# A change to a kernel

A Trainium2 kernel in Tile. Each change is traced through the code before it is run; then its result is given, and at the end why.

## The inputs

From the reference program:

~~~python
kernel_name = 'mk_flamingo_gated_d2_seqx_r4_af06a6'
~~~

The reference program's inputs, by name, type and shape:

~~~text
x: float32 [2, 1024, 256]
ctx_2048: float32 [2, 77, 512]
mask_BxS2_if0: int32 [2, 77]
g_xattn: float32 [2]
g_ffn: float32 [2]
L0_xattn_W_in: float32 [256, 256]
L0_xattn_b_in: float32 [256]
L0_xattn_g_res: float32 [256]
L0_xattn_g_init: float32 [512]
L0_ffn_Wr: float32 [256, 8]
L0_ffn_br: float32 [8]
L0_ffn_W1: float32 [8, 256, 1024]
L0_ffn_b1: float32 [8, 1024]
L0_ffn_W2: float32 [8, 1024, 256]
L0_ffn_b2: float32 [8, 256]
L1_xattn_w_qkv: float32 [768, 256]
L1_xattn_w_proj: float32 [256, 256]
L1_xattn_b_proj: float32 [256]
L1_ffn_gate_w: float32 [32, 256]
L1_ffn_w1: float32 [32, 256, 192]
L1_ffn_w3: float32 [32, 256, 192]
L1_ffn_w2: float32 [32, 192, 256]
L1_ffn_e_bias: float32 [32]
~~~

## The kernel

This version passes the check below. Parts that the changes do not touch are left out, as marked.

~~~python
import math
from contextlib import ExitStack
import numpy as np
import concourse.bacc as bacc
import concourse.bass as bass
import concourse.tile as tile
from concourse import bass_utils, mybir
from concourse.bass import ds
F32 = mybir.dt.float32
F16 = mybir.dt.float16
BF16 = mybir.dt.bfloat16
I32 = mybir.dt.int32
# ... lines 13 to 16 left out
DRAM = bass.MemoryType.DRAM
P = 128
D = 256
S = 1024
T = 2048
NT = T // P
# ... lines 23 to 26 left out
E0, K0, H0 = 8, 2, 1024
E1, K1, I1 = 32, 4, 192
W1N = 8 * I1 + 3 * D
POOL_LO = tuple((e, n) for e in range(2) for n in range(2))
PREP = ((0, 1), (2, 3), (4, 5))
STEPS = (1, 4, 6, 8, 10)
NEXT = {1: 4, 2: 5, 3: 6}
LATE = {1: (6,), 3: (7,)}
STAGE = (4, 5, 6, 7, 5, 6, 7, None)
NS0 = (T * K0 + E0 * (P - 1)) // P
NS1 = (T * K1 + E1 * (P - 1)) // P
BIG = float(1 << 18)
EPS = 1e-5
NH, HD = 16, 16
NKT = S // P + 1
# ... lines 42 to 47 stand in the diff
C_E = C_P + 1
C_EC = C_E + 32
C_BLK = C_EC + 1
C_N = C_BLK + 8
Q_WIN, Q_GR, Q_BIN, Q_GI, Q_BR, Q_G4, Q_EB, Q_BP, Q_WR, Q_GW, Q_B1, Q_N = (
    0, 512, 514, 770, 1026, 1034, 1038, 1070, 1326, 1342, 1406, 1470)
def make_consts():
    c = np.zeros((P, C_N), np.float32)
    i = np.arange(P)
    c[:, C_ID:C_ID + P] = np.eye(P)
    c[:, C_US:C_US + P] = i[:, None] < i[None, :]
# ... lines 59 to 74 left out
def drain(g):
    for _ in g:
        pass
class Chain:
    def __init__(self, gens):
        self.gens = list(gens)
    def add(self, g):
        self.gens.append(g)
    def step(self):
        while self.gens:
            try:
                next(self.gens[0])
                return True
            except StopIteration:
                self.gens.pop(0)
        return False
    def rest(self):
        while self.step():
            pass
class Prog:
    def __init__(self, nc, tc, io, stop=None):
        self.nc, self.tc, self.io, self.stop = nc, tc, io, stop
    def rsqrt(self, pool, v, n):
# ... lines 98 to 103 left out
        for _ in range(3):
# ... lines 105 to 141 left out
    def setup(self, cp):
        nc, io = self.nc, self.io
        self.x = cp.tile([P, NT, D], F32, name="xres")
# ... lines 145 to 167 left out
        tg = cp.tile([P, 4], F32, name="tg")
        nc.scalar.activation(tg[:], par[:, Q_G4:Q_G4 + 4], AF.Tanh)
        self.tg = tg
    def depool_common(self, cp, wp, pp, big):
        nc, cst, par = self.nc, self.cst, self.par
        cx = big[0][:NC2, 0:2048].bitcast(F32).rearrange("p (b d) -> p b d", b=2)
        nc.sync.dma_start(cx, self.io["ctx"].rearrange("b p d -> p b d"))
        tg0 = self.tg[:, 0:1]
        mf = wp.tile([NC2, 2], F32, name="mf")
        nc.vector.tensor_copy(mf[:], self.mi[:])
        pb = pp.tile([NC2, 512], F32, tag="pm", name="pb", bufs=1)
# ... lines 179 to 196 left out
        for b in range(2):
            nc.scalar.activation(big[0][:NC2, 3072 + 512 * b:3584 + 512 * b].bitcast(BF16), cx[:, b, :], AF.Square, accum_out=ss[:NC2, b:b + 1])
# ... lines 199 to 201 left out
        return dict(cx=cx, bi=bi, io_t=io_t, p1=p1, bt=bt, r=r, big=big[1], r3=big[0][:NC2, 3072:3584].bitcast(F32))
    def depool(self, b, C, cp, wp, pp):
        nc, cst, par = self.nc, self.cst, self.par
        tg0 = self.tg[:, 0:1]
# ... lines 206 to 216 left out
        self.oh.append(oh)
        hp = C["big"][:NC2, 3584:4096].bitcast(F32)
        nc.vector.scalar_tensor_tensor(hp, C["cx"][:, b, 0:D], C["r"][:NC2, b:b + 1], par[:NC2, Q_GI:Q_GI + D],
                                       ALU.mult, ALU.mult)
        pd = pp.tile([NC2, 512], F32, tag="pm", name="pd", bufs=1)
# ... lines 222 to 225 left out
        self.dep.append(dep)
# ... lines 227 to 230 left out
    def layer0_stats(self, tiles, wp):
        nc = self.nc
        mv, r = self.stats(wp, [self.x[:, i, :] for i in tiles], 1.0 + EPS, EPS * EPS)
        rt = wp.tile([P, len(tiles)], F32, tag="rt", name="rt", bufs=4)
        nc.vector.tensor_scalar(rt[:], r[:], self.tg[:, 0:1], None, ALU.mult)
        return self.shift_scale(wp, mv, rt[:], len(tiles), "nb0"), rt
# ... lines 237 to 245 left out
        py = pp.tile([P, D], F32, tag="py", name="py")
# ... lines 247 to 252 left out
    def router(self, g, R, wp, pp):
        nc, tc = self.nc, self.tc
        E, K = R["E"], R["K"]
        tiles = list(range(4 * g, 4 * g + 4))
        mv, r = self.stats(wp, [self.x[:, i, :] for i in tiles], 1.0, EPS)
# ... lines 258 to 260 left out
        for j, i in enumerate(tiles):
            xn = wp.tile([P, D], F32, tag="xn2", name="xn2", bufs=R["nxn"])
# ... lines 263 to 266 left out
            pl = R["pay"].tile([P, row_words(K)], I32, tag=R["name"] + "pay", name="pay", bufs=R["npay"])
            ph = pl[:, 0:D].bitcast(F16)
            pay.append(pl)
            nc.scalar.copy(ph[:, 0:D], xn[:])
            R["lo"].tensor_tensor(ph[:, D:2 * D], xn[:], ph[:, 0:D], ALU.subtract)
# ... lines 272 to 280 left out
            yield
        if R["kind"] == "softmax":
            sel = L
            nc.vector.tensor_tensor(L[:], L[:], R["bias"][:, None, :].to_broadcast([P, 4, E]), ALU.add)
        else:
            val = wp.tile([P, 4, E], F32, tag="val", name="val", bufs=R.get("one", 2))
# ... lines 287 to 289 left out
            sel = wp.tile([P, 4, E], F32, tag="sel", name="sel", bufs=R.get("one", 2))
# ... lines 291 to 294 left out
        if R["kind"] == "softmax":
            val = wp.tile([P, 4, E], F32, tag="val", name="val", bufs=R.get("one", 2))
            nc.vector.tensor_tensor(val[:], sel[:], m8[:, :, 0:1].to_broadcast([P, 4, E]), ALU.subtract)
            nc.scalar.activation(val[:], val[:], AF.Exp)
        nc.vector.memset(m8[:, :, K:8], 3.0e38)
# ... lines 300 to 304 left out
        yield
        w = R["mk"].tile([P, 4, E], F32, tag="w", name="w", bufs=4 if R["kind"] == "softmax" else 2)
# ... lines 307 to 310 left out
        nc.vector.tensor_scalar(sm[:], sm[:], R["gate"], None, ALU.mult)
        nc.vector.tensor_tensor(w[:], w[:], sm[:, :, None].to_broadcast([P, 4, E]), ALU.mult)
        yield
        pr = pp.tile([P, 4, E], F32, tag=R["tags"][1], name="pr", bufs=R["tags"][3])
        for j in range(4):
            terms = [(self.us16, mk[:, j, :])] + [(self.on16, mk[:, q, :]) for q in range(j)]
            if g:
                terms.append((self.on16, R["cum"][:]))
            for n, (a, m) in enumerate(terms):
                nc.tensor.matmul(pr[:, j, :], a[:], m, start=(n == 0), stop=(n == len(terms) - 1))
        pv = wp.tile([P, 4, E], F32, tag="pv", name="pv")
        nc.vector.tensor_tensor(pv[:], R["noff"][:, None, :].to_broadcast([P, 4, E]), pr[:], ALU.subtract)
        nc.vector.tensor_tensor(pv[:], pv[:], mk[:], ALU.mult)
# ... lines 324 to 329 left out
        yield
        v8 = wp.tile([P, 4, 8], F32, tag="v8", name="v8")
        for j in range(4):
            nc.vector.max(v8[:, j, :], pv[:, j, :])
        ix = R["mk"].tile([P, 4, K], I32, tag="ix", name="ix")
        nc.vector.tensor_scalar(ix[:], v8[:, :, 0:K], -1.0, BIG, ALU.mult, ALU.add)
        eq = wp.tile([P, 4, K, E], F32, tag="eq", name="eq", bufs=R.get("one", 2))
        nc.vector.tensor_tensor(eq[:], pv[:, :, None, :].to_broadcast([P, 4, K, E]),
                                v8[:, :, 0:K, None].to_broadcast([P, 4, K, E]), ALU.is_equal)
        nc.vector.tensor_tensor(eq[:], eq[:], w[:, :, None, :].to_broadcast([P, 4, K, E]), ALU.mult)
        wk = wp.tile([P, 4, 3, K], F32, tag="wk", name="wk")
        nc.gpsimd.iota(wk[:, :, 2, :], [[P * K, 4], [1, K]], base=4 * g * P * K, channel_multiplier=K,
# ... lines 342 to 344 left out
        yield
        for j in range(4):
            nc.vector.tensor_copy(pay[j][:, D:].bitcast(F32), wk[:, j].rearrange("p a k -> p (a k)"))
            for k in range(K):
# ... lines 349 to 351 left out
                if R["sc"]:
                    tc.declare_no_dep(b.ins, group=R["name"], reason="every row of the table has one writer")
                tc.add_to_no_dep_group(R["name"], b.ins)
                R["sc"].append(b)
            yield
        R["w"].append(w)
    def slot_rows(self, j, R, xg, wp, sc):
        nc = self.nc
        K = R["K"]
        rec = xg[:, D:].bitcast(F32).rearrange("p (a k) -> p a k", a=3)
        eq = wp.tile([P, K], F32, tag="sr_eq", name="sr_eq")
        t = wp.tile([P, 2, K], F32, tag="sr_t", name="sr_t")
# ... lines 364 to 366 left out
        nc.vector.tensor_tensor(t[:], rec[:, 1:3, :], eq[:, None, :].to_broadcast([P, 2, K]), ALU.mult)
# ... lines 368 to 371 left out
    def prefill(self, R, zt, e=None):
        E = R["E"]
        n = row_words(R["K"])
# ... lines 375 to 377 left out
    def tables(self, R, cp, wp, pp):
        nc, cst = self.nc, self.cst
        E, NS = R["E"], R["NS"]
        J = cst[:, C_J:C_J + NS]
# ... lines 382 to 397 left out
        oh = wp.tile([P, NS], F32, tag="t_oh", name="t_oh")
        o2 = wp.tile([P, NS], F32, tag="t_o2", name="t_o2")
# ... lines 400 to 403 left out
        one = self.ones[:E]
        nc.vector.tensor_scalar(lh[:E, 0, :], one, cst[:E, C_EC:C_EC + 1], None, ALU.mult)
        nc.vector.tensor_scalar(lh[:E, 1, :], one, te[:E, 1:2], None, ALU.mult)
        nc.vector.tensor_scalar(lh[:E, 2, :], one, n[:E], None, ALU.mult)
        nc.vector.tensor_copy(lh[:E, 3, :], one)
        ps = pp.tile([P, 4, NS], F32, tag=R["tags"][1], name="ps", bufs=R["tags"][3])
        for q in range(4):
            nc.tensor.matmul(ps[:, q, :], lh[:E, q, :], oh[:E], start=True, stop=True)
        v = wp.tile([P, 4, NS], F32, tag="t_v", name="t_v")
        nc.vector.tensor_copy(v[:], ps[:])
        A, B, N, U = (v[:, q, :] for q in range(4))
        t128 = wp.tile([P, NS], F32, tag="t_t128", name="t_t128")
        w0 = wp.tile([P, NS], F32, tag="t_w0", name="t_w0")
        a = wp.tile([P, NS], F32, tag="t_a", name="t_a")
# ... lines 418 to 424 left out
        row = cp.tile([P, NS], I32, name=R["name"] + "row")
        nc.vector.tensor_copy(row[:], a[:])
        rowp = cp.tile([P, NS], F32, name=R["name"] + "rowp")
        nc.vector.tensor_scalar(rowp[:], a[:], self.pcol, None, ALU.add)
        ex = cp.tile([P, NS], I32, name=R["name"] + "ex")
        nc.vector.tensor_scalar(a[:], A, R["wmul"] / REG, None, ALU.mult)
        nc.vector.tensor_copy(ex[:], a[:])
        lo = wp.tile([P, NS], F32, tag="t_lo", name="t_lo")
        hi = wp.tile([P, NS], F32, tag="t_hi", name="t_hi")
        nc.vector.tensor_tensor(lo[:], t128[:], w0[:], ALU.subtract)
        nc.vector.tensor_tensor(hi[:], N, w0[:], ALU.subtract)
        nc.vector.tensor_scalar(lo[:], lo[:], self.pcol, None, ALU.is_gt)
        nc.vector.tensor_scalar(hi[:], hi[:], self.pcol, None, ALU.is_le)
        nc.vector.tensor_tensor(lo[:], lo[:], hi[:], ALU.max)
        tr = cp.tile([P, NS], F32, name=R["name"] + "tr")
        nc.vector.tensor_scalar(a[:], J, float(P), float(T * R["K"]), ALU.mult, ALU.add)
        nc.vector.tensor_scalar(a[:], a[:], self.pcol, None, ALU.add)
        nc.vector.tensor_tensor(tr[:], a[:], lo[:], ALU.mult)
        R["row"], R["ex"], R["tr"], R["rowp"] = row, ex, tr, rowp
        R["tab"] = []
        for n, t in enumerate(R.get("vals", ())):
# ... lines 446 to 449 left out
            pt = pp.tile([P, NS], F32, tag=R["tags"][1], name="pt_w", bufs=R["tags"][3])
            nc.tensor.matmul(pt[:], tt[:], oh[:E], start=True, stop=True)
            o = cp.tile([P, NS], F32, name=R["name"] + f"tab{n}")
            nc.vector.tensor_copy(o[:], pt[:])
            R["tab"].append(o)
    def w0_load(self, e, W, sp):
        nc, io = self.nc, self.io
        for n, w in enumerate((W["w1"], W["w"])):
            if STAGE[e]:
                t = w[:, STAGE[e], :].bitcast(F32)
            else:
                t = sp.tile([P, 2048], F32, tag="wst", name="wst")[:]
# ... lines 462 to 466 left out
    def w0_prep(self, es, W, pp, tag="pw", bufs=1):
# ... lines 468 to 489 left out
        yield
        for i, e in enumerate(es):
            for n in range(2):
                src = W["wf"].pop((e, n))
                sc = s[:, n * ne + i:n * ne + i + 1]
                if n == 0:
                    v = W["w1"][:, e, :].rearrange("p (s c) -> p s c", s=2)
                    hi, lo = v[:, 0, :], v[:, 1, :]
                else:
                    v = W["w"][:, e, :].rearrange("p (c s d) -> p c s d", c=8, s=2)
                    hi, lo = v[:, :, 0, :], v[:, :, 1, :]
                    src = src.rearrange("p (c d) -> p c d", c=8)
                nc.scalar.activation(hi, src, AF.Identity, scale=sc)
                if (e, n) in POOL_LO:
                    nc.scalar.activation(src, src, AF.Identity, scale=sc)
                    nc.gpsimd.tensor_tensor(lo, src, hi, ALU.subtract)
                else:
                    nc.vector.scalar_tensor_tensor(lo, src, sc, hi, ALU.mult, ALU.subtract)
                yield
            if e in NEXT:
                self.w0_load(NEXT[e], W, None)
    def slot0_load(self, j, R, W, wp, pp):
# ... lines 512 to 514 left out
        xg = wp.tile([P, row_words(R["K"])], I32, tag="xg", name="xg", bufs=3)
# ... lines 516 to 520 left out
        for h, (r, copy) in enumerate(((rs, nc.vector.tensor_copy), (ra, nc.scalar.copy))):
            w = wp.tile([P, 4, 512], F16, tag="w1s", name="w1s", bufs=3)
            copy(w[:], wv[:, ds(r * 4096, 4096)].rearrange("p (a c) -> p a c", a=4)[:, :, 512 * h:512 * h + 512])
            w1.append(w)
# ... lines 525 to 529 left out
        return dict(xg=xg, w1=w1, xt=xt, r=rs)
# ... lines 531 to 562 left out
        py = pp.tile([P, 2, D], F32, tag="py", name="py", bufs=2)
# ... lines 564 to 566 left out
                             start=(m == 0), stop=False)
            nc.tensor.matmul(py[:, 0, :], hl[:, m, :], wflat[:, ds(o, 256)], start=False, stop=(m == 7))
        y = wp.tile([P, D], F32, tag="y", name="y", bufs=2)
        nc.scalar.activation(y[:], py[:, 0, :], AF.Identity, scale=sc)
        nc.vector.scalar_tensor_tensor(y[:], py[:, 1, :], sc, y[:], ALU.mult, ALU.add)
        self.y_out(R, c["ix"], y)
    def y_out(self, R, ix, y):
        nc, tc = self.nc, self.tc
        b = nc.gpsimd.indirect_dma_start(out=R["y"][:], out_offset=bass.IndirectOffsetOnAxis(ap=ix[:, 0:1], axis=0),
                                         in_=y[:], in_offset=None)
        if R["ysc"]:
# ... lines 578 to 590 stand in the diff
        nc.vector.tensor_scalar(wpj[:], wpj[:], self.tg[:, 1:2], None, ALU.mult)
        bp = tp.tile([P, D], F32, name="bproj", bufs=1)
        nc.vector.tensor_scalar(bp[:], par[:, Q_BP:Q_BP + D], self.tg[:, 1:2], None, ALU.mult)
        wf = []
        ss = sp.tile([P, 2], F32, name="wqs", bufs=1)
        hs = sp.tile([P, 2, NH], F32, name="hs", bufs=1)
        for k in range(2):
            t = stage("wqkv")[:, 0:3 * D]
            nc.sync.dma_start(t, io["w_qkvT"][P * k:P * k + P, :])
            nc.vector.tensor_scalar(t[:, 0:D], t[:, 0:D], 0.25, None, ALU.mult)
            sq = stage("wqsq")
            nc.scalar.activation(sq[:, 0:3 * D], t, AF.Square, accum_out=ss[:, k:k + 1])
            nc.vector.tensor_reduce(hs[:, k, :], sq[:, D:2 * D].rearrange("p (h d) -> p h d", h=NH), AX.X, ALU.add)
            wf.append(t)
# ... lines 605 to 607 left out
        for k in range(2):
            nc.tensor.matmul(pt[:, NH:2 * NH], self.ones, hs[:, k, :], start=(k == 0), stop=(k == 1))
# ... lines 610 to 614 left out
        kb = cp.tile([P, NH], F32, name="kb")
        nc.vector.tensor_scalar(kb[:], pt[:, NH:2 * NH], 256.5, None, ALU.mult)
        cs = stage("cs")[:, 0:2 * D].rearrange("p (b d) -> p b d", b=2)
        nc.scalar.activation(cs, cxv[:, :, 0:D], AF.Square)
        cn = sp.tile([P, NH, 2], F32, name="cn", bufs=1)
        nc.vector.tensor_reduce(cn[:].rearrange("p h b -> p b h"), cs.rearrange("p b (h d) -> p b h d", h=NH),
                                AX.X, ALU.add)
        cm = sp.tile([P, NH], F32, name="cm", bufs=1)
        nc.vector.tensor_reduce(cm[:], cn[:], AX.X, ALU.max)
        ct = pp.tile([NH, P], F32, tag=tag, name="ct")
        nc.tensor.transpose(ct[:], cm[:], self.ident)
        ch = sp.tile([NH, 1], F32, name="ch", bufs=1)
        nc.vector.tensor_reduce(ch[:], ct[:], AX.X, ALU.max)
        dg = sp.tile([NH, NH], F32, name="dg", bufs=1)
        nc.vector.tensor_scalar(dg[:], self.ident[:NH, :NH], ch[:], None, ALU.mult)
        cb = pp.tile([P, 512], F32, tag=tag, name="cb")
        nc.tensor.matmul(cb[:, 0:NH], self.ones[:NH], dg[:], start=True, stop=True)
        nc.vector.tensor_tensor(kb[:], kb[:], cb[:, 0:NH], ALU.max)
        return dict(w=w, inv=si, wpj=wpj, bp=bp, kb=kb, V=[], qkh={}, qT={}, kT={}, o={}, cneg=[], qn=[],
                    qkd=dp.tile([2, 4, P, 8, 2, 64], F32, name="qkd"))
    def attn_setup(self, A, cp):
        nc = self.nc
        cx = cp.tile([P, 2, 2 * D], F32, name="cx1")
        nc.sync.dma_start(cx[:NC2], self.io["ctx"].rearrange("b p d -> p b d"))
# ... lines 639 to 645 stand in the diff
            nc.vector.tensor_copy(Vv[:NC2, NKT - 1, :, 0:HD], cx[:NC2, b, D:2 * D].rearrange("p (h d) -> p h d", h=NH))
            A["V"].append((V, Vv))
            A["cneg"].append(cp.tile([P, 8, NH], F32, name=f"cneg{b}"))
# ... lines 649 to 656 stand in the diff
    def attn_qkv(self, b, j, mv, r, A, wp, pp):
        nc = self.nc
        xn = wp.tile([P, D], F32, tag="xna", name="xna")
        nc.vector.tensor_scalar(xn[:], self.x[:, 8 * b + j, :], mv[:, j, 0:1], r[:, j:j + 1], ALU.subtract, ALU.mult)
        xh = wp.tile([P, 2 * D], F16, tag="xha", name="xha")
        nc.vector.tensor_copy(xh[:, 0:D], xn[:])
        nc.vector.tensor_tensor(xh[:, D:2 * D], xn[:], xh[:, 0:D], ALU.subtract)
        yield
        pt = pp.tile([P, 4, P], F16, tag="pa", name="pt_a")
        for q in range(4):
            nc.tensor.transpose(pt[:, q, :], xh[:, P * q:P * q + P], self.idh[:])
        xt = wp.tile([P, 4, P], F16, tag="xta", name="xta")
# ... lines 669 to 682 stand in the diff
                nc.tensor.matmul(pv[:], xt[:, 2 * q + k, :], w[:, k, s, 512:768], start=(n == 0), stop=(n == 5))
                n += 1
        qe = wp.tile([P, 512], F32, tag="qe", name="qe")
        qk = qe[:]
        vo, vi = A["V"][b][1][:, j, :, 0:HD], pv[:].rearrange("p (h d) -> p h d", h=NH)
        if b:
            nc.vector.tensor_scalar(qk, pq[:], inv, None, ALU.mult)
            nc.vector.tensor_scalar(vo, vi, inv, None, ALU.mult)
        else:
            nc.scalar.activation(qk, pq[:], AF.Identity, scale=inv)
            nc.scalar.activation(vo, vi, AF.Identity, scale=inv)
        sq = wp.tile([P, D], F32, tag="sqa", name="sqa", bufs=1)
        nc.gpsimd.tensor_tensor(sq[:], qk[:, 0:D], qk[:, 0:D], ALU.mult)
        nc.vector.tensor_reduce(A["qn"][b][:, j, :], sq[:].rearrange("p (h d) -> p h d", h=NH), AX.X, ALU.add)
# ... lines 697 to 699 left out
        yield
    def attn_bound(self, b, A, wp, pp):
        nc = self.nc
        a = wp.tile([P, 8, NH], F32, tag="ba", name="ba", bufs=1)
        t = wp.tile([P, 8, NH], I32, tag="bt", name="bt", bufs=1)
        nc.vector.tensor_tensor(a[:], A["qn"][b][:], A["kb"][:, None, :].to_broadcast([P, 8, NH]), ALU.mult)
# ... lines 706 to 710 left out
        pt = pp.tile([1, P], F32, tag="pa", name="pt_b")
# ... lines 712 to 717 left out
    def attn_split(self, b, hg, side, A, wp, pp, act=False):
        nc = self.nc
        n = 8 + side
        if side == 0:
            sp, dst = A["qsp"], A["qT"][b, hg]
        else:
            sp, dst = A["ksp"], A["kT"][b, hg]
        r = wp.tile([P, 8, 4, HD], F32, tag="sr", name="sr", bufs=1)
        if (b, hg) not in A["qkh"]:
            t = wp.tile([P, 8, 2, 64], F32, tag="qkh", name="qkh")
            nc.sync.dma_start(t[:], A["qkd"][b, hg])
            A["qkh"][b, hg] = t
        src = A["qkh"][b, hg][:, :, side, :].rearrange("p t (h d) -> p t h d", h=4)
        parts = [(sp[:, 0:8], src, r[:])]
        if side:
            rc = wp.tile([P, 1, 4, HD], F32, tag="src", name="src", bufs=1)
            cs = A["cx"][:NC2, b:b + 1, 64 * hg:64 * hg + 64].rearrange("p t (h d) -> p t h d", h=4)
            parts.append((sp[:NC2, 8:9], cs, rc[:NC2]))
        for v, x, rr in parts:
            nc.vector.tensor_copy(v[:, :, :, 0:16], x)
            nc.vector.tensor_tensor(rr, x, v[:, :, :, 0:16], ALU.subtract)
# ... lines 739 to 752 stand in the diff
            r1 = wp.tile([P, 8, 4], F32, tag="s3c", name="s3c")
            nc.vector.tensor_copy(sp[:, :, :, 96], c)
            nc.vector.tensor_tensor(r1[:], c, sp[:, :, :, 96], ALU.subtract)
            nc.vector.tensor_copy(sp[:, :, :, 97], r1[:])
            nc.vector.tensor_tensor(sp[:, :, :, 98], r1[:], sp[:, :, :, 97], ALU.subtract)
        for t0 in range(0, n, 2):
            m = min(2, n - t0)
            pt = pp.tile([KR, 2, 4, P], BF16, tag="pa", name="pt_h")
            for t in range(m):
                for h in range(4):
                    nc.tensor.transpose(pt[:, t, h, :], sp[:, t0 + t, h, 0:KR], self.idb[:])
            d = dst[:, :, P * t0:P * (t0 + m)].rearrange("p h (t c) -> p t h c", t=m)
            (nc.scalar.copy if act and (t0 // 2) % 2 else nc.vector.tensor_copy)(d, pt[:, 0:m])
            yield
    def attn_tiles(self, b, hg, side, A, ap):
        if side == 0:
            A["qT"][b, hg] = ap.tile([KR, 4, S], BF16, tag="qT", name="qT", bufs=2)
        else:
# ... lines 771 to 779 stand in the diff
            for t in range(8):
                mx = wp.tile([P, 4, 2], F32, tag="mx", name="mx")
                pc = pp.tile([P, 4, NC2], F32, tag="pm", name="pc_m", bufs=1)
                for h in range(4):
                    q = qT[0:96, h, P * t:P * t + P]
                    ps = pp.tile([P, 2, 512], F32, tag="ps", name="ps_m")
                    for c in range(2):
                        nc.tensor.matmul(ps[:, c, :], q, kT[0:96, h, 512 * c:512 * c + 512], start=True, stop=True)
                    nc.vector.tensor_reduce(mx[:, h, 0:1], ps[:].rearrange("p a b -> p (a b)"), AX.X, ALU.max)
                    nc.tensor.matmul(pc[:, h, :], q, kT[0:96, h, S:S + NC2], start=True, stop=True)
# ... lines 790 to 792 left out
                nc.vector.tensor_scalar(A["cneg"][b][:, t, 4 * hg:4 * hg + 4], m[:], -1.0, None, ALU.mult)
    def attn_heads(self, b, hg, qb, A, wp, pp):
        nc = self.nc
        qT, kT, V = A["qT"][b, hg], A["kT"][b, hg], A["V"][b][0]
        q0 = 512 * qb
        acc = pp.tile([P, 512], F32, tag="acc", name="acc", bufs=1)
        prev = None
        for kt in range(NKT + 1):
            cur = []
            if kt < NKT:
                for pr in range(2):
                    ps = pp.tile([P, 2, 512], F32, tag="ps", name="ps")
                    for u in range(2):
                        h = 2 * pr + u
                        nc.tensor.matmul(ps[:, u, :], kT[:, h, P * kt:P * kt + P], qT[:, h, q0:q0 + 512],
                                         start=True, stop=True)
                    pe = wp.tile([P, 2, 512], F32, tag="pexp", name="pexp", bufs=4)
                    nc.scalar.activation(pe[:], ps[:], AF.Exp)
                    cur.append(pe)
            if prev is not None:
                for u in range(4):
                    v = VW * (NH * (kt - 1) + 4 * hg + u)
                    nc.tensor.matmul(acc[32 * u:32 * u + 32, :], V[:, v:v + 32], prev[u // 2][:, u % 2, :],
                                     start=(kt == 1), stop=(kt == NKT))
            prev = cur
            yield
        ot = wp.tile([P, 512], F32, tag="ot", name="ot")
        nc.vector.tensor_copy(ot[:], acc[:])
        pt = pp.tile([P, 4, 4, 32], F32, tag="pa", name="pt_o")
        for t in range(4):
            nc.tensor.transpose(pt[:, t].rearrange("p h d -> p (h d)"), ot[:, P * t:P * t + P], self.ident)
        rc = wp.tile([P, 4, 4], F32, tag="rc", name="rc")
        nc.vector.reciprocal(rc[:], pt[:, :, :, HD])
        o = A["o"][b, qb]
        nc.vector.tensor_tensor(o[:].rearrange("p t (g h d) -> p t g h d", g=4, h=4)[:, :, hg], pt[:, :, :, 0:HD],
                                rc[:, :, :, None].to_broadcast([P, 4, 4, HD]), ALU.mult)
    def attn_out(self, b, qb, t, A, wp, pp):
        nc = self.nc
        x = self.x[:, 8 * b + 4 * qb + t, :]
        o = A["o"][b, qb]
        pt = pp.tile([P, 2, P], F32, tag="pa", name="pt_p")
# ... lines 834 to 837 left out
        py = pp.tile([P, D], F32, tag="pm", name="py_p", bufs=1)
# ... lines 839 to 842 left out
        yield
    def attention(self, R0, dp, W1, route, after):
        nc, tc = self.nc, self.tc
        with ExitStack() as so:
            tp = so.enter_context(tc.tile_pool(name="att", bufs=2, side="right", reuse_waits="tile"))
            pp = so.enter_context(tc.tile_pool(name="atp", bufs=2, space=PSUM, reuse_waits="tile"))
            late = []
            def finish(b, qb, A):
                for t in range(4):
                    yield from self.attn_out(b, qb, t, A, tp, pp)
                if route:
                    yield from route(2 * b + qb, tp, pp)
            with ExitStack() as st:
                self.attn_main(st, R0, dp, W1, tp, pp, finish, late)
            after()
            Chain(late).rest()
    def attn_main(self, st, R0, dp, W1, tp, pp, finish, late):
# ... lines 860 to 870 stand in the diff
            mv, r = self.stats(wp, [self.x[:, 8 * b + j, :] for j in range(8)], 1.0, EPS)
            for j in range(8):
                yield from self.attn_qkv(b, j, mv, r, A, wp, pp)
        def split(b, hg, side, act=False):
# ... lines 875 to 906 stand in the diff
        nc, io = self.nc, self.io
        t = sp.tile([P, 2048], F32, tag="wst", name="wsq")
        for n, src in enumerate(("w1", "w3", "w2")):
            nc.sync.dma_start(t[:, 384 * n:384 * n + 384], io[src][e].rearrange("a b -> (a b)").rearrange("(p c) -> p c", p=P))
        nc.scalar.activation(t[:, 0:768], t[:, 0:768], AF.Square, accum_out=W["ss"][:, 0, e:e + 1])
        nc.scalar.activation(t[:, 768:1152], t[:, 768:1152], AF.Square, accum_out=W["ss"][:, 1, e:e + 1])
    def w1_scales(self, W, cp, pp):
        nc = self.nc
        pt = pp.tile([P, 2 * E1], F32, tag="pa", name="pt_v")
        nc.tensor.matmul(pt[:], self.ones, W["ss"][:].rearrange("p a e -> p (a e)"), start=True, stop=True)
        s, si = self.scale_of(cp, pt[:], 2 * E1)
        _, inv1, f, inv2 = W["vals"]
        nc.vector.tensor_copy(inv1[:], si[:, 0:E1])
        nc.vector.tensor_scalar(f[:], s[:, 0:E1], 2.0 ** -15, None, ALU.mult)
        nc.vector.scalar_tensor_tensor(inv2[:], inv1[:], 2.0 ** 15, inv1[:], ALU.mult, ALU.mult)
        nc.vector.tensor_tensor(inv2[:], inv2[:], si[:, E1:2 * E1], ALU.mult)
        W["s"] = s
    def w1_prep(self, e, W, sp):
        nc, io = self.nc, self.io
        wf = sp.tile([P, 2, 2, I1], F32, tag="v_wf", name="v_wf")
        for n, src in enumerate(("w1", "w3")):
            nc.sync.dma_start(wf[:, :, n, :], io[src][e].rearrange("(k p) i -> p k i", p=P))
        w2 = sp.tile([P, 2, D], F32, tag="v_w2", name="v_w2")
# ... lines 930 to 932 left out
        yield
        wo = sp.tile([P, W1N], F16, tag="v_wo", name="v_wo", bufs=1)
# ... lines 935 to 937 left out
        s1, s2 = W["s"][:, e:e + 1], W["s"][:, E1 + e:E1 + e + 1]
        nc.vector.tensor_scalar(hl[:, :, 0, :], src, s1, None, ALU.mult)
        nc.vector.scalar_tensor_tensor(hl[:, :, 1, :], src, s1, hl[:, :, 0, :], ALU.mult, ALU.subtract)
        yield
        nc.vector.tensor_scalar(h2[:, 0::2, :], w2[:], s2, None, ALU.mult)
        nc.vector.scalar_tensor_tensor(h2[:, 1, :], w2[:, 0, :], s2, h2[:, 0, :], ALU.mult, ALU.subtract)
        nc.vector.scalar_tensor_tensor(h2[64:, 2, :], w2[64:, 1, :], s2[64:], h2[64:, 2, :], ALU.mult, ALU.subtract)
        nc.sync.dma_start(W["wd"][P * e:P * e + P, :], wo[:])
        yield
    def moe1_setup(self, cp):
        nc, R = self.nc, self.R1
        w3 = cp.tile([P, 2, 3, E1], BF16, name="gw3", bufs=1)
        self.split3(cp, [w3[:, :, q, :] for q in range(3)],
                    self.par[:, Q_GW:Q_GW + 2 * E1].rearrange("p (k e) -> p k e", k=2), [P, 2, E1])
        R["w3"] = w3
        R["noff"] = cp.tile([P, E1], F32, name="noff1", bufs=1)
        nc.vector.tensor_scalar(R["noff"][:], self.cst[:, C_E:C_E + E1], -1.0, BIG, ALU.mult, ALU.add)
        R["pay"] = cp
    def slot1_load(self, j, R, W, wp, pp):
        nc = self.nc
        rr = nc.sync.value_load(R["row"][0:1, j:j + 1], min_val=0, max_val=E1 * REG)
        xg = wp.tile([P, row_words(K1)], I32, tag="xg", name="xg", bufs=6)
        nc.sync.dma_start(xg[:], R["xd"][ds(rr, P), :])
        return dict(xg=xg)
# ... lines 962 to 970 left out
    def slot1_up(self, j, c, R, W, wp, pp):
        nc = self.nc
        ne = min(j + 1, E1)
        xt = c["xt"]
        inv1, f, inv2 = (t[:, j:j + 1] for t in R["tab"])
        with self.tc.issue_after(self.pe_last.ins):
            r = nc.tensor.value_load(R["ex"][0:1, j:j + 1], min_val=0, max_val=(ne - 1) * W1N)
# ... lines 978 to 996 left out
    def slot1_aT(self, j, c, wp, pp):
        nc = self.nc
        a = c["a"]
        pt = pp.tile([P, 2, 2, P], F16, tag="pa", name="pt_a", bufs=2)
# ... lines 1001 to 1003 left out
        at = wp.tile([P, 2, 2, P], F16, tag="aT", name="aT")
        nc.vector.tensor_copy(at[:], pt[:])
        c["at"] = at
    def slot1_down(self, j, c, R, W, wp, pp):
        nc = self.nc
        ne = min(j + 1, E1)
        at, r = c["at"], c["r"] + 8 * I1
        wv = W["w"][:, 0:ne, :].rearrange("p e c -> p (e c)")
        py = pp.tile([P, D], F32, tag="py", name="py", bufs=2)
# ... lines 1013 to 1017 left out
    def moe1_weights(self, W):
        nc = self.nc
        W["mp"] = W["st"].enter_context(self.tc.tile_pool(name="m1", bufs=1, reuse_waits="tile"))
        W["w"] = W["mp"].tile([P, E1, W1N], F16, name="w1r")
        for e in range(E1):
            nc.sync.dma_start(W["w"][:, e, :], W["wd"][P * e:P * e + P, :])
    def moe1(self, R, W):
        nc, tc = self.nc, self.tc
        with ExitStack() as st:
            mp = W["mp"]
            pp = st.enter_context(tc.tile_pool(name="m1p", bufs=2, space=PSUM, reuse_waits="tile"))
            R["tags"] = ("pt", "py", 2, 2)
            R["vals"] = W["vals"][1:]
            with ExitStack() as s2:
                self.tables(R, mp, s2.enter_context(tc.tile_pool(name="tab1", bufs=1, side="right", reuse_waits="tile")), pp)
            wp = st.enter_context(tc.tile_pool(name="m1w", bufs=2, side="right", reuse_waits="tile"))
            st.enter_context(tc.manual_schedule(engines={mybir.EngineType.SP}))
            ctx = {}
            for t in range(NS1 + 5):
                if t < NS1:
                    ctx[t] = self.slot1_load(t, R, W, wp, pp)
                if 0 <= t - 1 < NS1:
                    self.slot1_xT(t - 1, ctx[t - 1], wp, pp)
                if 0 <= t - 2 < NS1:
                    self.slot1_up(t - 2, ctx[t - 2], R, W, wp, pp)
                if 0 <= t - 4 < NS1:
                    self.slot1_aT(t - 4, ctx[t - 4], wp, pp)
                if 0 <= t - 5 < NS1:
                    self.slot1_down(t - 5, ctx.pop(t - 5), R, W, wp, pp)
        W["st"].close()
        with ExitStack() as st:
            wp = st.enter_context(tc.tile_pool(name="c1w", bufs=4, reuse_waits="tile"))
            yv = R["y"][0:T * K1, :].rearrange("(i p k) d -> p i k d", p=P, k=K1)
            ov = self.io["out"].rearrange("b (i p) d -> p (b i) d", p=P)
            for i in range(NT):
                yt = wp.tile([P, K1, D], F32, tag="yt", name="yt")
                nc.sync.dma_start(yt[:], yv[:, i])
                nc.vector.tensor_tensor(yt[:, 0:2, :], yt[:, 0:2, :], yt[:, 2:4, :], ALU.add)
                nc.gpsimd.tensor_tensor(yt[:, 0, :], yt[:, 0, :], yt[:, 1, :], ALU.add)
                nc.vector.tensor_tensor(yt[:, 0, :], self.x[:, i, :], yt[:, 0, :], ALU.add)
                nc.scalar.dma_start(ov[:, i, :], yt[:, 0, :])
    def run(self):
        nc, tc, io = self.nc, self.tc, self.io
        with ExitStack() as top:
            cp = top.enter_context(tc.tile_pool(name="cp", bufs=1, reuse_waits="tile"))
            dp = top.enter_context(tc.tile_pool(name="dp", bufs=1, space=DRAM))
# ... lines 1064 to 1070 stand in the diff
            self.R1 = R1
            W1 = dict(wd=dp.tile([P * E1, W1N], F16, name="w1wd"))
            W1["ss"] = cp.tile([P, 2, E1], F32, name="w1ss")
            self.W1 = W1
            W1["vals"] = [None] + [cp.tile([P, E1], F32, name=f"v1_{n}") for n in range(3)]
# ... lines 1076 to 1082 stand in the diff
            W1["st"] = top.enter_context(ExitStack())
            self.attention(R0, dp, W1, lambda g, wp, pp: self.router(g, R1, wp, pp), lambda: self.moe1_weights(W1))
            if self.stop == "x3":
                self.dump()
                return
            self.moe1(R1, W1)
    def dump(self):
        ov = self.io["out"].rearrange("b (i p) d -> p (b i) d", p=P)
        for g in range(4):
            self.nc.sync.dma_start(ov[:, 4 * g:4 * g + 4, :], self.x[:, 4 * g:4 * g + 4, :])
    def moe0(self, cp, dp, zt):
        nc, tc, io, cst = self.nc, self.tc, self.io, self.cst
        with ExitStack() as st:
            mp = st.enter_context(tc.tile_pool(name="m0", bufs=1, reuse_waits="tile"))
            sm = st.enter_context(tc.tile_pool(name="m0s", bufs=2, reuse_waits="tile"))
            R = dict(name="r0", E=E0, K=K0, NS=NS0, kind="softmax", gate=self.tg[:, 2:3], wmul=1, tags=("pth", "pm", 2, 1), sc=[], ysc=[], w=[], npay=16, nxn=4, act=True, lo=nc.vector, wdw=row_words(K0))
            R["xd"] = dp.tile([(E0 + 1) * REG, row_words(K0)], I32, name="xd0")
            R["y"] = dp.tile([T * K0 + NS0 * P, D], F32, name="y0")
            R["mk"] = st.enter_context(tc.tile_pool(name="mk0", bufs=2, reuse_waits="tile"))
            W = dict(small=sm)
# ... lines 1103 to 1109 left out
            st.enter_context(tc.manual_schedule(engines={mybir.EngineType.SP}))
            with ExitStack() as s2:
                W["pp"] = s2.enter_context(tc.tile_pool(name="m0p", bufs=1, space=PSUM, reuse_waits="tile"))
                w1p = s2.enter_context(tc.tile_pool(name="l0c", bufs=1, reuse_waits="tile"))
                pp = s2.enter_context(tc.tile_pool(name="l0p", bufs=2, space=PSUM, reuse_waits="tile"))
                R["pay"] = s2.enter_context(tc.tile_pool(name="pay0", bufs=16, reuse_waits="tile"))
                wp = s2.enter_context(tc.tile_pool(name="l0w", bufs=3, reuse_waits="tile"))
                tbp = s2.enter_context(tc.tile_pool(name="tab0", bufs=1, reuse_waits="tile"))
                tw = s2.enter_context(tc.tile_pool(name="l0t", bufs=1, reuse_waits="tile"))
# ... lines 1119 to 1132 left out
                st0.append(self.layer0_stats(range(8, 16), wp))
# ... lines 1134 to 1140 left out
                preps = Chain(self.w0_prep(es, W, W["pp"]) for es in PREP)
                for i in range(NT):
                    if i in STEPS:
                        preps.step()
                    self.layer0(i, *st0[i // 8], i % 8, wp, pp)
                for g in range(4):
                    drain(self.router(g, R, wp, pp))
                self.tables(R, mp, tbp, pp)
                preps.rest()
            with ExitStack() as s2:
                wp = s2.enter_context(tc.tile_pool(name="s0w", bufs=2, reuse_waits="tile"))
                pp = s2.enter_context(tc.tile_pool(name="s0p", bufs=2, space=PSUM, reuse_waits="tile"))
                sp = s2.enter_context(tc.tile_pool(name="m0w", bufs=2, reuse_waits="tile"))
                self.w0_load(7, W, sp)
                ctx = {}
                for t in range(NS0 + 2):
# ... lines 1157 to 1159 left out
                    if t in LATE:
                        drain(self.w0_prep(LATE[t], W, pp, "pt", 1))
# ... lines 1162 to 1165 left out
                    if 5 <= t < 5 + E1:
                        self.w1_norm(t - 5, self.W1, sp)
                    if 2 <= t < E1 + 3:
                        self.prefill(self.R1, zt, t - 2)
                    if 8 <= j < 8 + NT:
                        i = j - 8
                        pw = pp.tile([P, 512], F32, tag="py", name="pw")
                        nc.tensor.transpose(pw[:E0, :P], R["w"][i // 4][:, i % 4, :], self.ident)
                        wt = wp.tile([E0, P], F32, tag="wt", name="wt", bufs=1)
                        nc.scalar.copy(wt[:], pw[:E0, :P])
                        pb2 = pp.tile([P, 512], F32, tag="py", name="pb2")
# ... lines 1177 to 1190 stand in the diff
    inp = {k: np.asarray(v) for k, v in inputs.items()}
    a = {k: np.ascontiguousarray(inp[v]) for k, v in NAMES.items()}
    a["mask"] = np.ascontiguousarray(inp["mask_BxS2_if0"].T)
    a["w_qkvT"] = np.ascontiguousarray(inp["L1_xattn_w_qkv"].T)
    a["w_projT"] = np.ascontiguousarray(inp["L1_xattn_w_proj"].T)
    def halves(w):
        return w.reshape(2, P, -1).transpose(1, 0, 2).reshape(P, -1)
    def rows(v):
        return np.broadcast_to(v[None, :], (P, v.shape[0]))
    a["par"] = np.ascontiguousarray(np.concatenate([
# ... lines 1201 to 1206 left out
def build(arrays, stop=None):
    nc = bacc.Bacc("TRN2", target_bir_lowering=False, num_devices=1)
    io = {k: nc.dram_tensor(k, v.shape, mybir.dt.from_np(v.dtype), kind="ExternalInput").ap()
          for k, v in arrays.items()}
    io["out"] = nc.dram_tensor("out", (2, S, D), F32, kind="ExternalOutput").ap()
# ... lines 1212 to 1219 left out
~~~

## The check

Each version is built for the chip and then run in the instruction-level simulator with its race detector on. The run must end, and the outputs must be finite and agree with the reference within bounds. A version can fail by a data race, a semaphore race, a deadlock, NaN or inf, wrong values, a read of memory that it has not written, or a refusal by the build. The simulator fills memory that was never written with NaN and refuses most reads of bytes that still belong to an earlier tile. Tile gives a tile its slot at its first write; tiles of one tag take their slots in the order in which the code first writes them, while other ready work may be reordered; a deadlock over slots is found when the kernel is built. The race detector takes semaphore waits and drains, with what follows from them, as order. Queue order serves between TensorE's matmuls and transposes, except in the row-tile case below; on another engine it does not order a compute instruction's write after an earlier compute instruction's read, whatever the distance. It also counts as data races, when nothing orders them, two engines on one PSUM bank and 32-partition quadrant, reads included; two matmuls from different row tiles of one tiling mode into one bank and quadrant; and two Pool instructions in which different Q7 cores both read or both write the same 16 partitions, the cores being counted from each operand's start partition. A wait on an engine's compute instruction covers its earlier compute instructions. Most reads of SBUF or PSUM bytes last written under another tensor's name are refused, padding included.

## Change 1, to the kernel above

~~~diff
--- before.py
+++ after.py
@@ -42,6 +42,8 @@
 VW = 17
 CLIM = 800.0
 KR, KW = 99, 100
+ORDER = (((0, 0), (0, 1), (1, 0), (1, 1), (2, 0), (2, 1), (3, 0), (3, 1)),
+         ((0, 0), (0, 1), (1, 0), (1, 1), (2, 0), (3, 0), (3, 1), (2, 1)))
 C_ID, C_US, C_ONE, C_LTI, C_LMT = 0, 128, 256, 384, 512
 C_J = C_LMT + NC2
 C_P = C_J + 96
@@ -578,13 +580,14 @@
             tc.declare_no_dep(b.ins, group=R["name"] + "y", reason="every row of the results has one writer")
         tc.add_to_no_dep_group(R["name"] + "y", b.ins)
         R["ysc"].append(b)
-    def attn_weights(self, cp, tp, sp, pp, dp, tag):
+    def attn_weights(self, cp, tp, last, sp, pp, dp, tag):
         nc, io, par = self.nc, self.io, self.par
         def stage(name):
             return sp.tile([P, 1024], F32, tag="wst", name=name)
         cx = stage("cx0")
         cxv = cx[:].rearrange("p (b d) -> p b d", b=2)
-        nc.gpsimd.memset(cx[:], 0.0)
+        with self.tc.issue_after(last.ins):
+            nc.gpsimd.memset(cx[:], 0.0)
         nc.sync.dma_start(cxv[:NC2], io["ctx"].rearrange("b p d -> p b d"))
         wpj = tp.tile([P, 2, D], F32, name="wproj", bufs=1)
         nc.sync.dma_start(wpj[:], io["w_projT"].rearrange("(k p) n -> p k n", p=P))
@@ -639,7 +642,7 @@
         A["cx"] = cx
         for b in range(2):
             V = cp.tile([P, NKT * NH * VW + 16], F32, name=f"vaug{b}")
-            nc.gpsimd.memset(V[:], 0.0)
+            nc.gpsimd.memset(V[:, (NKT - 1) * NH * VW:], 0.0)
             Vv = V[:, 0:NKT * NH * VW].rearrange("p (t h d) -> p t h d", t=NKT, h=NH)
             nc.gpsimd.memset(Vv[:, 0:NKT - 1, :, HD:VW], 1.0)
             nc.gpsimd.memset(Vv[:NC2, NKT - 1, :, HD:VW], 1.0)
@@ -649,8 +652,7 @@
             A["qn"].append(cp.tile([P, 8, NH], F32, name=f"qn{b}"))
         qt = cp.tile([P, 8, 4, KW], BF16, name="qsp")
         kt = cp.tile([P, NKT, 4, KW], BF16, name="ksp")
-        nc.gpsimd.memset(qt[:, :, :, 96:KW], 0.0)
-        nc.gpsimd.memset(kt[:], 0.0)
+        nc.gpsimd.memset(kt[:, NKT - 1], 0.0)
         nc.gpsimd.memset(kt[:, 0:NKT - 1, :, 96:KR], 1.0)
         nc.gpsimd.memset(kt[:NC2, NKT - 1, :, 96:KR], 1.0)
         A["qsp"], A["ksp"] = qt, kt
@@ -669,14 +671,18 @@
         (nc.vector.tensor_copy if b else nc.scalar.copy)(xt[:], pt[:])
         yield
         w, inv = A["w"], A["inv"]
-        pq = pp.tile([P, 512], F32, tag="pa", name="pq")
+        if b:
+            pq = pp.tile([P, 512], F32, tag="pa", name="pq")
+            pv = pp.tile([P, D], F32, tag="pm", name="pv1", bufs=1)
+        else:
+            t = pp.tile([P, 2, 512], F32, tag="ps", name="pqv")
+            pq, pv = t[:, 0, :], t[:, 1, 0:D]
         n = 0
         for k in range(2):
             for s, q in ((0, 0), (0, 1), (1, 0)):
                 nc.tensor.matmul(pq[:], xt[:, 2 * q + k, :], w[:, k, s, 0:512], start=(n == 0), stop=(n == 5))
                 n += 1
         yield
-        pv = pp.tile([P, D], F32, tag="pm", name="pv1", bufs=1)
         n = 0
         for k in range(2):
             for s, q in ((0, 0), (0, 1), (1, 0)):
@@ -739,14 +745,14 @@
             nc.vector.tensor_copy(v[:, :, :, 16:32], rr)
             if side == 0:
                 nc.vector.tensor_tensor(v[:, :, :, 32:48], rr, v[:, :, :, 16:32], ALU.subtract)
-                nc.gpsimd.tensor_copy(v[:, :, :, 48:64], v[:, :, :, 0:16])
-                nc.gpsimd.tensor_copy(v[:, :, :, 64:80], v[:, :, :, 0:16])
-                nc.gpsimd.tensor_copy(v[:, :, :, 80:96], v[:, :, :, 16:32])
+                nc.vector.tensor_copy(v[:, :, :, 48:64], v[:, :, :, 0:16])
+                nc.vector.tensor_copy(v[:, :, :, 64:80], v[:, :, :, 0:16])
+                nc.vector.tensor_copy(v[:, :, :, 80:96], v[:, :, :, 16:32])
             else:
                 nc.vector.tensor_tensor(v[:, :, :, 48:64], rr, v[:, :, :, 16:32], ALU.subtract)
-                nc.gpsimd.tensor_copy(v[:, :, :, 32:48], v[:, :, :, 0:16])
-                nc.gpsimd.tensor_copy(v[:, :, :, 80:96], v[:, :, :, 0:16])
-                nc.gpsimd.tensor_copy(v[:, :, :, 64:80], v[:, :, :, 16:32])
+                nc.vector.tensor_copy(v[:, :, :, 32:48], v[:, :, :, 0:16])
+                nc.vector.tensor_copy(v[:, :, :, 80:96], v[:, :, :, 0:16])
+                nc.vector.tensor_copy(v[:, :, :, 64:80], v[:, :, :, 16:32])
         yield
         if side == 0:
             c = A["cneg"][b][:, :, 4 * hg:4 * hg + 4]
@@ -771,9 +777,12 @@
             A["kT"][b, hg] = ap.tile([KR, 4, NKT * P], BF16, tag="kT", name="kT", bufs=2)
     def attn_max(self, b, A, ap, wp, pp):
         nc = self.nc
+        for side in range(2):
+            self.attn_tiles(b, 0, side, A, ap)
         for hg in range(4):
             for side in range(2):
-                self.attn_tiles(b, hg, side, A, ap)
+                d = A["kT" if side else "qT"]
+                d[b, hg] = d[b, 0]
                 for _ in self.attn_split(b, hg, side, A, wp, pp):
                     pass
             qT, kT = A["qT"][b, hg], A["kT"][b, hg]
@@ -860,11 +869,12 @@
         nc, tc = self.nc, self.tc
         ap = st.enter_context(tc.tile_pool(name="at", bufs=1, reuse_waits="tile"))
         with ExitStack() as s2:
-            A = self.attn_weights(ap, tp, s2.enter_context(tc.tile_pool(name="atst", bufs=5, reuse_waits="tile")), pp, dp, "pa")
+            A = self.attn_weights(ap, tp, R0["ysc"][-1], s2.enter_context(tc.tile_pool(name="atst", bufs=5, reuse_waits="tile")), pp, dp, "pa")
         wp = st.enter_context(tc.tile_pool(name="atw", bufs=2, reuse_waits="tile"))
         v1 = st.enter_context(tc.tile_pool(name="v1", bufs=2, reuse_waits="tile"))
-        self.attn_setup(A, ap)
-        self.combine0(range(8), R0, wp)
+        with tc.issue_after(R0["ysc"][-1].ins):
+            self.attn_setup(A, ap)
+        drain(self.combine0(range(8), R0, wp, "pexp", 4))
         self.moe1_setup(tp)
         self.w1_scales(W1, ap, pp)
         def proj(b):
@@ -875,32 +885,40 @@
             self.attn_tiles(b, hg, side, A, ap)
             yield from self.attn_split(b, hg, side, A, wp, pp, act)
         drain(proj(0))
-        self.combine0(range(8, NT), R0, wp)
         prep = Chain(self.w1_prep(e, W1, v1) for e in range(E1))
-        bg = Chain([proj(1)])
-        for b in range(2):
+        bg = Chain([self.combine0(range(8, NT), R0, wp, "qkh", 2), proj(1)])
+        def bound(b):
             fl = self.attn_bound(b, A, wp, pp)
             with tc.If(nc.values_load(fl[0:1, 0:1], min_val=0, max_val=1) > 0):
+                qkh = A["qkh"]
+                A["qkh"] = {}
                 self.attn_max(b, A, ap, wp, pp)
-                A["qkh"] = {}
-            drain(split(b, 0, 1, b == 0))
-            drain(split(b, 0, 0, b == 0))
+                A["qkh"] = qkh
+        bound(0)
+        drain(split(0, 0, 1, True))
+        drain(split(0, 0, 0, True))
+        A["left"] = {(b, qb): 4 for b in range(2) for qb in range(2)}
+        for b in range(2):
             for qb in range(2):
                 A["o"][b, qb] = (tp if b else wp).tile([P, 4, D], F32, tag="otok", name="otok", bufs=2)
-            for hg in range(4):
-                for qb in range(2):
-                    if qb == 0 and hg < 3:
-                        first = Chain([split(b, hg + 1, 1), split(b, hg + 1, 0)])
-                    for _ in self.attn_heads(b, hg, qb, A, wp, pp):
+            for hg, qb in ORDER[b]:
+                nxt = {(0, 0): (b, 1), (1, 0): (b, 2), (2, 0): (b, 3), (3, 0): (1, 0) if b == 0 else None}.get((hg, qb))
+                if nxt == (1, 0):
+                    bg.rest()
+                    bound(1)
+                if nxt:
+                    first = Chain([split(*nxt, 1), split(*nxt, 0)])
+                for _ in self.attn_heads(b, hg, qb, A, wp, pp):
+                    first.step()
+                    if (b, hg, qb) == (1, 2, 0):
                         first.step()
-                        bg.step()
-                        if b == 1 and hg == 3:
-                            bg.step()
-                        prep.step()
-                    if qb == 1 and hg < 3:
-                        first.rest()
-                    if hg == 3:
-                        (late if (b, qb) == (1, 1) else bg.gens).append(finish(b, qb, A))
+                    bg.step()
+                    prep.step()
+                if qb == 1 or (b, hg, qb) == (1, 2, 0):
+                    first.rest()
+                A["left"][b, qb] -= 1
+                if A["left"][b, qb] == 0:
+                    (late if (b, qb) == (1, 1) else bg.gens).append(finish(b, qb, A))
         bg.rest()
         prep.rest()
     def w1_norm(self, e, W, sp):
@@ -1064,7 +1082,7 @@
             self.setup(cp)
             zt = cp.tile([P, row_words(K1)], I32, name="zt")
             nc.gpsimd.memset(zt[:], 0)
-            R1 = dict(name="r1", E=E1, K=K1, NS=NS1, kind="sigmoid", gate=self.tg[:, 3:4], wmul=W1N, npay=4, nxn=2, one=1, act=False, lo=nc.vector,
+            R1 = dict(name="r1", E=E1, K=K1, NS=NS1, kind="sigmoid", gate=self.tg[:, 3:4], wmul=W1N, npay=7, nxn=2, one=1, act=False, lo=nc.vector,
                       tags=("pa", "pm", 2, 1), sc=[], ysc=[], w=[], bias=self.par[:, Q_EB:Q_EB + E1])
             R1["xd"] = dp.tile([(E1 + 1) * REG, row_words(K1)], I32, name="xd1")
             R1["y"] = dp.tile([T * K1 + NS1 * P, D], F32, name="y1")
@@ -1076,7 +1094,7 @@
             R0 = self.moe0(cp, dp, zt)
             if self.stop == "x2":
                 with tc.tile_pool(name="c0w", bufs=1, reuse_waits="tile") as wp:
-                    self.combine0(range(NT), R0, wp, "yt")
+                    drain(self.combine0(range(NT), R0, wp, "yt", 3))
                 self.dump()
                 return
             R1["mk"] = top.enter_context(tc.tile_pool(name="mk1", bufs=2, reuse_waits="tile"))
@@ -1177,14 +1195,15 @@
                         nc.tensor.matmul(pb2[:, :D], wt[:], b2[:], start=True, stop=True)
                         nc.vector.tensor_tensor(self.x[:, i, :], self.x[:, i, :], pb2[:, :D], ALU.add)
         return R
-    def combine0(self, tiles, R, wp, tag="pexp"):
+    def combine0(self, tiles, R, wp, tag, bufs):
         nc = self.nc
         yv = R["y"][0:T * K0, :].rearrange("(i p k) d -> p i k d", p=P, k=K0)
         for i in tiles:
-            yt = wp.tile([P, K0, D], F32, tag=tag, name="yt", bufs=4)
+            yt = wp.tile([P, K0, D], F32, tag=tag, name="yt", bufs=bufs)
             nc.sync.dma_start(yt[:], yv[:, i])
             nc.gpsimd.tensor_tensor(yt[:, 0, :], yt[:, 0, :], yt[:, 1, :], ALU.add)
             nc.vector.tensor_tensor(self.x[:, i, :], self.x[:, i, :], yt[:, 0, :], ALU.add)
+            yield
 NAMES = dict(x="x", ctx="ctx_2048", W1="L0_ffn_W1", W2="L0_ffn_W2", b2="L0_ffn_b2",
              w1="L1_ffn_w1", w3="L1_ffn_w3", w2="L1_ffn_w2")
 def host_arrays(inputs):
~~~

### Trace

1. Hunks in order.
- `ORDER`: head-group order; batch 1 ends (2,0),(3,0),(3,1),(2,1).
- `attn_weights`: the `cx0` memset is queued after the last `y0` scatter.
- `vaug`: memset narrowed to the last key tile and the 16-element tail.
- `qsp` memset removed; `ksp` memset narrowed to tile 8.
- `attn_qkv`: for b=0, `pq` and `pv` are two banks of one "ps" tile.
- `attn_split`: six copies move from Pool to VectorE.
- `attn_max`: one qT and one kT tile serve all four groups.
- `attn_main`: setup under `issue_after`; `combine0` becomes a generator on "pexp" (4) and "qkh" (2); `bound(b)` saves and restores `A["qkh"]`; new loop.
- `npay` 4 to 7; the debug call and the `combine0` signature follow.

2. `vaug`: does a matmul read unwritten columns? The read is `V[:, v:v + 32]` with `v = VW * (NH * (kt - 1) + 4 * hg + u)`. In tiles 0 to 7, columns 0:16 of each head come from `vo` on 128 partitions and column 16 from the memset of 1.0, covering all 17. Tile 8 starts at 8·16·17 = 2176. The largest read is v = 17·143 = 2431 up to 2463, inside 2448+16 = 2464 and inside the zeroed range. Heads of b start after `proj(b)` has finished all eight j: `drain(proj(0))`, and `bg.rest()` for b=1. Every byte read has a writer.

3. `qsp` and `ksp`: transposes read `sp[:, t0 + t, h, 0:KR]`, columns 0:99. Side 0 writes 0:16, 16:32, 32:48, 48:64, 64:80, 80:96, then 96, 97, 98 singly, before the transpose loop. Side 1 writes the same six blocks for tiles 0 to 7, with 96:99 from the memset of 1.0. Tile 8 keeps its zero fill for partitions above `NC2`. Column 99 is now unwritten, except in tile 8 of `ksp`, and lies outside `0:KR`. The transpose count along the output is 128 per head, unaffected.

4. The six VectorE copies read and write disjoint 16-column blocks of the same bf16 SBUF tile, starting at partition 0. They read blocks written just before on the same engine; these are tracked tile accesses outside any critical section, so Tile places the waits. Operands are legal for VectorE.

5. "ps" for b=0: shape [P,2,512] F32 equals the other "ps" tiles, so the pool does not grow. `pq` is bank A, `pv` is the first 1 KiB of bank B. Each group opens with `start=(n == 0)`. The Trainium skill, PSUM — Partial Sum Buffer, states that a first matmul clears written-bits only in the bank holding its output, so `pv` leaves `pq` intact. Both are read by ScalarE for b=0. `drain(proj(0))` runs j=0..7 serially over two slots, each released by its two activations, with no other "ps" user between.

6. "qkh" slots (bufs 2, 4096 bytes; `yt` is 2048 bytes). Is a held slot needed by a read that waits on a later tile? Write order: Q(0,0) from `split(0,0,1)`, last read by `split(0,0,0)`. In heads(0,0,0), each trip runs `first.step()` then `bg.step()`: trip 1 writes Q(0,1), then yt8; trips 2 to 8 write yt9..yt15. `split(0,1,1)` takes 1+5 steps, so `split(0,1,0)` reads Q(0,1) at trip 7. Q(0,1) holds one slot and the yt tiles pass through the other, each released by its VectorE add, which needs only its own DMA and Pool add. yt8 waits on Q(0,0), already read. The side-0 reads depend on `qsp` and "sr", freed by earlier splits. No cycle forms. Later Q tiles come one at a time. The `y0` reads are moved later, still after the scatters.

7. Lines 697 to 699, which write `qkd`, are left out; `proj(1)` completes in `bg.rest()` before `split(1,0,·)`.

8. `bound(1)` placement: it is traced at (b,hg,qb)=(0,3,0), before heads(0,3,0) and (0,3,1). kT tiles in order: K00, K01, K02, K03, then Kmax inside the `If`, then K10. With two slots, K02's last reader is heads(0,2,1), traced before the `If`, and `first.rest()` there completed K03 and qT03. At the `If`, K03 is live, read after it, leaving one slot. The old code needed four tiles in turn; the new `attn_max` allocates one per side and aliases `d[b, hg] = d[b, 0]`. One slot suffices. The rewrite for hg+1 follows the max matmuls of hg as a tracked write-after-read. Entries `A["kT"][0, 3]` are not touched by `attn_max(1)`.

9. After the `If`: K10 takes the slot Kmax left, while K03 is read; `split` calls `attn_tiles` first, so the alias is replaced by a fresh tile before use. `A["qkh"]` is restored without the tiles loaded inside the branch, so `split(1,0,1)` reloads Q(1,0) outside it. Inside, Q(0,3) is dead and four Q tiles rotate over two slots. No generator is left half-run across the `If` holding "pa" or "pm": `bg.rest()` and `first.rest()` precede it; only `prep` is suspended, on its own pool. `cneg[1]` is final before `split(1,0,0)` reads it.

10. Batch 1 slots. Split lengths: side 1 has 6 steps, side 0 has 5, total 11; a heads call gives 10 trips. For (0,0),(1,0): K11 and K12 are written while the previous group is live, and finished by `first.rest()` at qb=1. At (1,2,0): two steps per trip, 20 ≥ 11, plus `first.rest()`, so K13 and qT13 are complete before (3,0). K13 needs K11's slot, last read in (1,1); K12 and K13 then stay live to (2,1) and (3,1), exactly two slots. Later `first.step()` calls on an empty chain return False.

11. Completion counts. b=0: `finish(0,0)` is appended after (3,0), `finish(0,1)` after (3,1). b=1, qb=0: (0,0),(1,0),(2,0),(3,0) reach zero at (3,0); qb=1: (0,1),(1,1),(3,1),(2,1) reach zero at the end and go to `late`. All four column groups of `o` are written first. "otok" for b=1 comes from `tp`, for b=0 from `wp`, so no slot is shared. `finish(0,·)` updates `x` tiles 0 to 7 only, after their last attention read. Routes run g = 0,1,2,3 in order, keeping `R["cum"]` sequential. `finish(1,0)` gets 20 steps plus `bg.rest()`, as many as before.

12. Shared "pa" and "pm" between `split` and `finish`: `pt_h` and `pt_p` are consumed before their yields; `pr` is read before the router's next yield. Router lines 272 to 280 are left out. `proj(1)` holds `pq` across a yield, with one other "pa" slot for the self-contained `pt_h`.

13. `issue_after`: the edges run from setup's Pool memsets to the last scatter, which depends on nothing in attention, so no cycle arises. Space: three more pay rows of about (256+12)·4 = 1072 bytes, 3.2 KiB; the total cannot be formed, since tiles of several pools are left out.

14. Weighing: no printed line shows an unwritten read, a race or a slot cycle. The riskiest access is Kmax taking a slot inside the `If` while K03 is live, closed by the single `attn_tiles(b, 0, side, A, ap)` call. Second is the unmeasured SBUF growth from `npay=7`. The forecast is a pass.

Verdict before the run: it passes the check (chance of passing: 66 in 100).

### Result

The version passed the check.

## Why change 1 passed

A near version deadlocked:

~~~text
DeadlockException: Deadlock detected!
Tile wk_15289 (needed by I-15290, InstIota from kernel.py::343) is waiting for a slot of tag 'wk' (without tag= or offset=, a tile's tag is its name) of pool 'att' (bufs=2); all of that tag's slots are held by wk_13422, wk_14058.
Tile qT_11373 (needed by I-11372, BassTileConditionalBlock from kernel.py::889) is waiting for a slot of tag 'qT' (without tag= or offset=, a tile's tag is its name) of pool 'at' (bufs=2); only 1 of that tag's slots is held (by qT_11048), but this control-flow block can't start until as many are free as its body uses.
[cut]
~~~

From that version to this one:

~~~diff
--- before.py
+++ after.py
@@ -778,7 +778,10 @@
     def attn_max(self, b, A, ap, wp, pp):
         nc = self.nc
+        for side in range(2):
+            self.attn_tiles(b, 0, side, A, ap)
         for hg in range(4):
             for side in range(2):
-                self.attn_tiles(b, hg, side, A, ap)
+                d = A["kT" if side else "qT"]
+                d[b, hg] = d[b, 0]
                 for _ in self.attn_split(b, hg, side, A, wp, pp):
                     pass
~~~

The weakest place is `bound(1)`. Change 1 traces it at group (0,3,0), before the heads of group 3 of batch 0, so `A["qT"][0, 3]` and `A["kT"][0, 3]` each hold one of two slots (`bufs=2`) across the `tc.If` and are read only after it. The rule comes from the message: a control-flow block cannot start "until as many are free as its body uses"; the count is capped at `bufs`, as the old four-tile body over two slots shows. One slot per tag is free, so the body may use one.

The lines that hold it are `self.attn_tiles(b, 0, side, A, ap)`, called once per side, and `d[b, hg] = d[b, 0]`. All four groups rewrite the same tile, as tracked accesses.

The near version calls `attn_tiles` inside the `hg` loop: four tiles per tag in the body. Its message shows `qT_11373`, needed by the `BassTileConditionalBlock`, waiting with one slot held by `qT_11048`, likely the tile of group (0,3), whose readers follow the block. The `wk` wait in `router` is likely downstream of the stalled block. Found at build, it yields no program.

In the kernel before the change the same four-tile body was safe because `attn_bound` for batch 1 came after all heads of batch 0, leaving both slots free. The pass is a simulator result; the chip was not run.

The trace in hindsight. The forecast was right. Step 8 decided it: K03 live across the `If`, one slot left, one tile per side; the near run confirms that risk, naming tag 'qT'. Step 8 assumed the block's slot rule, which the message now states.

Step 11 holds: "`finish(1,0)` gets 20 steps plus `bg.rest()`, as many as before". Before, it was appended after (3,0) and stepped twice per trip in (3,1) alone: 2·10 = 20, which matches, so the count stands; 

Steps 7 and 12 rested on left-out lines (`qkd` writes, router). Step 13 left the SBUF total for `npay=7` open; the build settles that it fits.

To carry over. When a Tile `If` block is moved to a point where tiles of a tag stay live across it, count the tag's free slots at the block's start against the tiles its body allocates under that tag.
